# A change to a kernel

A Trainium2 kernel in raw Bass for eight cores. Each change is traced through the code before it is run; then its result is given, and at the end why.

## The inputs

From the reference program:

~~~python
kernel_name = 'mk_conv_attn_hybrid_d2_conv_nhwc256_r4_cf2033'
~~~

The reference program's inputs, by name, type and shape, before any split over the cores:

~~~text
x: float32 [8, 56, 56, 64]
L0_conv_W: float32 [64, 64]
L1_attn_g_ffn1: float32 [64]
L1_attn_b_ffn1: float32 [64]
L1_attn_g_mhsa: float32 [64]
L1_attn_b_mhsa: float32 [64]
L1_attn_g_conv: float32 [64]
L1_attn_b_conv: float32 [64]
L1_attn_g_ffn2: float32 [64]
L1_attn_b_ffn2: float32 [64]
L1_attn_g_out: float32 [64]
L1_attn_b_out: float32 [64]
L1_attn_f1_ng: float32 [64]
L1_attn_f1_nb: float32 [64]
L1_attn_f1_w1: float32 [256, 64]
L1_attn_f1_b1: float32 [256]
L1_attn_f1_w2: float32 [64, 256]
L1_attn_f1_b2: float32 [64]
L1_attn_f2_ng: float32 [64]
L1_attn_f2_nb: float32 [64]
L1_attn_f2_w1: float32 [256, 64]
L1_attn_f2_b1: float32 [256]
L1_attn_f2_w2: float32 [64, 256]
L1_attn_f2_b2: float32 [64]
L1_attn_a_ng: float32 [64]
L1_attn_a_nb: float32 [64]
L1_attn_qkv_w: float32 [192, 64]
L1_attn_qkv_b: float32 [192]
L1_attn_rel_w: float32 [4, 16]
L1_attn_out_w: float32 [64, 64]
L1_attn_out_b: float32 [64]
L1_attn_c_ng: float32 [64]
L1_attn_c_nb: float32 [64]
L1_attn_pw1_w: float32 [128, 64]
L1_attn_pw1_b: float32 [128]
L1_attn_dw_w: float32 [64, 31]
L1_attn_dw_b: float32 [64]
L1_attn_bn_g: float32 [64]
L1_attn_bn_b: float32 [64]
L1_attn_pw2_w: float32 [64, 64]
L1_attn_pw2_b: float32 [64]
L1_ffn_gate_w: float32 [64, 16]
L1_ffn_gate_b: float32 [16]
L1_ffn_w1: float32 [16, 64, 128]
L1_ffn_w2: float32 [16, 64, 128]
L1_ffn_w3: float32 [16, 128, 64]
~~~

## The kernel

This version passes the check below. Parts that the changes do not touch are left out, as marked.

~~~python
from contextlib import ExitStack
import math
import numpy as np
import concourse.bass as bass
from concourse import mybir
from concourse.alu_op_type import AluOpType as ALU
ACT = mybir.ActivationFunctionType
AX = mybir.AxisListType
F32 = mybir.dt.float32
F16 = mybir.dt.float16
U32 = mybir.dt.uint32
ds = bass.ds
NCORES, SIDE, C = 8, 56, 64
T = SIDE * SIDE
HALF = T // 2
NCH = 4
CH = HALF // NCH
# ... lines 18 to 22 left out
HEADS, HD = 4, 16
# ... lines 24 to 29 left out
ATILE, HTILE = 128, 64
QT = AW // ATILE
assert AT0[NAC] == T and AWIDTHS[0] % HTILE == 0 and all(w % ATILE == 0 for w in AWIDTHS[1:])
FK = 2
FB = 2 * FK
TAPS = 31
PAD = TAPS // 2
EXPERTS, HID = 16, 128
TRIG0, NTRIG = C, 32
ONE_ROW = TRIG0 + 24
FEAT = TRIG0 + NTRIG
# ... lines 41 to 57 left out
EPS = 1e-5
LN_T, LN_F1, LN_MHSA, LN_A, LN_CONV, LN_C, LN_FFN2, LN_F2, LN_OUT, LN_T2 = range(10)
def build(nc, x, tables, trig, iota, sel, params, dw, w_conv, w_f1u, w_f1d, w_f2u, w_f2d,
          wqk, wv, wo, w_pw1, w_pw2, w_gate, b_gate, w_e1, w_e2, w_e3, out):
    with ExitStack() as ctx:
# ... lines 63 to 73 left out
        f1u, f1d = sb("f1u", [128, FB, 128]), sb("f1d", [128, FK, C])
        f2u, f2d = sb("f2u", [128, FB, 128]), sb("f2d", [128, FK, C])
# ... lines 76 to 78 left out
        CS = {n: cscaled[:, i, :] for i, n in enumerate(("ffn1", "mhsa", "conv", "ffn2"))}
        shift = sb("shift", [C, FEAT])
# ... lines 81 to 83 left out
        e3 = sb("e3", [128, EXPERTS, C])
        sel16 = sb("sel16", [128, EXPERTS // 2, 128], F16)
        xt = sb("xt", [TOK, NHT, 128])
        X = sb("X", [128, HALF])
        U = sb("U", [128, HALF])
        G = sb("G", [128, HALF])
        Z = sb("Z", [128, HALF])
        Z2 = sb("Z2", [128, HALF])
        XHL = sb("XHL", [128, 2, T], F16)
        OS = XHL[:, :, :].rearrange("p a t -> p (a t)").bitcast(F32)
        QB = sb("QB", [128, HEADS, T], F16)
# ... lines 95 to 100 stand in the diff
        hall = sb("hall", [128, T])
        hS, QP = hall[0:FEAT, :], hall[:, :].bitcast(F16).rearrange("p (e t) -> p e t", e=2)
# ... lines 103 to 114 left out
        FA = prf[:, 0:2 * FB * CH].rearrange("p (a f n) -> p a f n", a=2, f=FB)
# ... lines 116 to 120 left out
        CI, CX = [prf[:, k * (HALF + 2 * PAD):(k + 1) * (HALF + 2 * PAD)] for k in range(2)]
        SWAPS = [slice(CH * c + 2 * PAD if c else 0, CH * (c + 1) + 2 * PAD) for c in range(NCH)]
# ... lines 123 to 130 left out
        QM = prf[:, 2 * FB * CH:2 * FB * CH + HEADS * AWIDTHS[0] // 2].bitcast(F16).rearrange("p (h n) -> p h n", h=HEADS)
# ... lines 132 to 140 left out
        ps = ctx.enter_context(nc.psum_tensor("ps", [128, 8, 512], F32))
# ... lines 142 to 144 left out
        def isem(name):
            return sem(name)
        x_turned, x_copied = isem("x_turned"), isem("x_copied")
        gn_stat, gn_step, gn_mean, gn_var, gn_sd, gn_done = [
            isem(n) for n in ("gn_stat", "gn_step", "gn_mean", "gn_var", "gn_sd", "gn_done")]
        gsq_ready, nrm_ready, nclip_ready, nsd_ready, ninv_ready, xn_ready = [
            isem(n) for n in ("gsq_ready", "nrm_ready", "nclip_ready", "nsd_ready", "ninv_ready", "xn_ready")]
        dup_ready, hi_ready, lo_ready = isem("dup_ready"), isem("hi_ready"), isem("lo_ready")
        t_ready, t_copied = isem("t_ready"), isem("t_copied")
        sim_ready, relu_ready, simsq_ready, y_part, y_added = [
            isem(n) for n in ("sim_ready", "relu_ready", "simsq_ready", "y_part", "y_added")]
        cen_ready, csq_ready, var_ready, sd_ready, rstd_ready, norm_ready = [
            isem(n) for n in ("cen_ready", "csq_ready", "var_ready", "sd_ready", "rstd_ready", "norm_ready")]
        log_kept, cen_kept, scale_kept, u_scaled = isem("log_kept"), isem("cen_kept"), isem("scale_kept"), isem("u_scaled")
        up_ready, silu_ready, down_ready, u_ready = isem("up_ready"), isem("silu_ready"), isem("down_ready"), isem("u_ready")
        feat_ready, qk_ready, qk_hi, qk_copied, low_ready, v_ready, v_copied, v_zeroed = [
            isem(n) for n in ("feat_ready", "qk_ready", "qk_hi", "qk_copied", "low_ready", "v_ready", "v_copied", "v_zeroed")]
        qm_zeroed, qm_ready, lone_set, qp_ready = isem("qm_zeroed"), isem("qm_ready"), isem("lone_set"), isem("qp_ready")
        high_landed, low_landed = isem("high_landed"), isem("low_landed")
        st_ready, exp_ready, o_part, o_copied = [isem(n) for n in ("st_ready", "exp_ready", "o_part", "o_copied")]
        max_ready, mstep, mrow_ready, mq_ready = [isem(n) for n in ("max_ready", "mstep", "mrow_ready", "mq_ready")]
        max_read = [isem("max_read_even"), isem("max_read_odd")]
        den_ready, lden_ready, rden_ready, on_ready, proj_ready = [
            isem(n) for n in ("den_ready", "lden_ready", "rden_ready", "on_ready", "proj_ready")]
        glu_ready, sig_ready, ci_ready, halo_ready, tap_done, swap_ready, half_added, pec_ready, conv_ready, act_ready, pw2_ready = [
            isem(n) for n in ("glu_ready", "sig_ready", "ci_ready", "halo_ready", "tap_done", "swap_ready", "half_added", "pec_ready", "conv_ready", "act_ready", "pw2_ready")]
        gate_ready, tanh_ready = isem("gate_ready"), isem("tanh_ready")
        route_step = [isem("route_step_first"), isem("route_step_rest")]
        tok_ready, tok_copied = isem("tok_ready"), isem("tok_copied")
        h_ready, gsilu_ready, hid_ready, eo_ready, scaled_ready, sum_done, fin_ready, fin_added = [
            isem(n) for n in ("h_ready", "gsilu_ready", "hid_ready", "eo_ready", "scaled_ready", "sum_done", "fin_ready", "fin_added")]
        dp_zeroed, dp_turned, dp_copied, spread_ready, spread_copied = [
            isem(n) for n in ("dp_zeroed", "dp_turned", "dp_copied", "spread_ready", "spread_copied")]
        shift_added, out_added = isem("shift_added"), isem("out_added")
# ... lines 179 to 185 left out
        def tb(name):
            return tab[:, TAB[name], :]
        def pc(name, n=128):
            return par[0:n, PCOL[name]:PCOL[name] + 1]
        def hcol(c):
            return slice(c * CH, (c + 1) * CH)
        def act_power(act, n, ready, logs, powers, src, dst, bias, power, count, scale=1.0):
            for c in range(count + 1):
                if c < count:
                    ready(c)
                    act.activation(SD[:, hcol(c % NCH)], src(c), ACT.Ln, bias=bias, scale=scale).then_inc(logs, 1)
# ... lines 197 to 204 left out
        with nc.Block() as block:
# ... lines 206 to 235 left out
            def _(pe):
                def supports(first, end):
                    for i, (j, p, m, h, lo) in enumerate(pieces[:end]):
                        if i >= first:
                            mm = pe.matmul(ps[p:p + m, j // TB, C * (j % TB):C * (j % TB) + C], G[:, lo:lo + m],
# ... lines 241 to 250 left out
                pe.matmul(ps[:, 4, 0:1], tb("gnmix"), gn[:, 0:1], start=True, stop=True).then_inc(gn_mean, 1)
                pe.wait_ge(gn_step, 4)
                pe.matmul(ps[:, 5, 0:1], tb("gnmix"), gn[:, 4:5], start=True, stop=True).then_inc(gn_var, 1)
# ... lines 254 to 256 left out
                for c in range(NCH):
                    pe.wait_ge(gsq_ready, c + 1)
                    pe.matmul(ps[:, 4 + c, 0:CH], tb("sum"), SQ[:, hcol(c)], start=True, stop=True).then_inc(nrm_ready, 1)
                supports(*SUPPORTS_AT[1])
                for u in range(2 * NCH):
                    c, h = u // 2, u % 2
# ... lines 263 to 271 stand in the diff
                for dst, src in first_loads:
                    act.dma_start(dst, src).then_inc(first_loaded, 16)
                act.preload_act_table_set(LN_EXP)
                for k in range(NB):
                    cols, n = bank_cols(k)
                    act.wait_ge(x_turned, k + 1)
                    act.activation(X[:, cols], ps[:, k, 0:n], ACT.Copy).then_inc(x_copied, 1)
                act.wait_ge(gn_var, 1)
                act.wait_ge(eps_made, 2)
                act.activation(gn[:, 5:6], ps[:, 5, 0:1], ACT.Ln, bias=pc("eps5")).then_inc(gn_sd, 1)
                act.wait_ge(gn_sd, 1)
                act.activation(gn[:, 6:7], gn[:, 5:6], ACT.Exp, scale=-0.5).then_inc(gn_sd, 1)
                for c in range(NCH):
                    act.wait_ge(gn_done, c + 1)
                    act.activation(SQ[:, hcol(c)], G[:, hcol(c)], ACT.Square).then_inc(gsq_ready, 1)
                act_power(act, 0, lambda c: act.wait_ge(nclip_ready, c + 1), nsd_ready, ninv_ready,
                          lambda c: SQ[:, hcol(c)], RS, 0.0, -0.5, NCH)
                for u in range(2 * NCH):
                    c, h = u // 2, u % 2
                    act.wait_ge(dup_ready, u + 1)
                    act.activation(XHL[:, 0, HALF * h + CH * c:HALF * h + CH * (c + 1)], ps[:, 4 + u % 4, 0:CH], ACT.Copy).then_inc(hi_ready, 1)
# ... lines 293 to 302 left out
            def _(dve):
                dve.memset(pc("eps5"), EPS).then_inc(eps_made, 1)
                dve.memset(pc("eps_sq"), EPS * EPS).then_inc(eps_made, 1)
# ... lines 306 to 333 left out
        with nc.Block() as block:
# ... lines 335 to 399 left out
            def _(pool):
                done = [0]
                def step(ins):
# ... lines 403 to 410 left out
                    step(pool.tensor_scalar(w, tb("center"), pc(f"g_{n}"), None, ALU.mult))
# ... lines 412 to 453 left out
            def _(dve):
                for n in range(NSIM):
# ... lines 456 to 458 left out
                    dve_square(dve, n)
# ... lines 460 to 512 stand in the diff
                        for h in range(2):
                            mm = pe.matmul(ps[64 * h:64 * h + 64, ffn_bank(c - 1) + DOWN_BANK, 0:CH], down[:, k, :], FA[:, (c - 1) % 2, FK * h + k, :],
                                           start=(k == 0), stop=(k == FK - 1))
                    mm.then_inc(down_ready, 1)
        def act_ffn(act, f, bias):
# ... lines 518 to 532 stand in the diff
            return slice(AT0[m], AT0[m] + AWIDTHS[m])
        def full_tiles(m):
# ... lines 535 to 549 left out
        def pe_max_step(pe, m, p):
            g = steps_before(m) + p
            kc, n = divmod(p, steps_per_kc(m))
            keys, bank = slice(QC * kc, QC * (kc + 1)), 3 + 2 * (g % 2)
# ... lines 554 to 556 left out
            def operands(h, queries):
# ... lines 558 to 568 left out
            else:
                for h in range(HEADS):
                    half = slice(HTILE * (h % 2), HTILE * (h % 2 + 1))
# ... lines 572 to 591 left out
        def pe_max_rows(pe, m, bank):
            pe.wait_ge(mstep, m * 4 + 4)
            for h in range(HEADS):
# ... lines 595 to 598 left out
                if half_tile(m):
                    half = slice(HTILE * (h % 2), HTILE * (h % 2 + 1))
# ... lines 601 to 603 left out
        def act_max_rows(act, m, bank):
            act.wait_ge(mrow_ready, m + 1)
            for h in range(HEADS):
                act.activation(QB[MROW:MROW + 2, h, chunk(m)], ps[32 * h:32 * h + 2, bank, 0:AWIDTHS[m]], ACT.Copy).then_inc(mq_ready, 1)
        with nc.Block() as block:
# ... lines 609 to 611 left out
            assert QKBANK[0] != VBANK[(VGROUPS - 1) % 2]
            PER_KC = steps_per_kc(0)
            assert AWIDTHS[0] <= QC
            @block.tensor
            def _(pe):
                def project(i):
                    pe.wait_ge(norm_ready, NCH * LN_A + min((QC * (i + 1) - 1) // CH + 1, NCH))
                    for part in range(2):
# ... lines 620 to 622 left out
                        pe.matmul(ps[:, QKBANK[part], 0:QC], wqk_sb[:, part, :], hS[:, QC * i:QC * (i + 1)],
                                  start=True, stop=True).then_inc(qk_ready, 1)
                def project_values(g):
                    if g >= 2:
                        pe.wait_ge(v_copied, g - 1)
# ... lines 628 to 638 stand in the diff
                pe.wait_ge(qm_ready, HEADS)
                for kc in range(NQC):
                    pe.wait_ge(qk_hi, 2 * (kc + 1))
                    for n in range(PER_KC):
# ... lines 643 to 645 left out
                        for g, step in enumerate(VALUES_AFTER):
                            if step == PER_KC * kc + n:
# ... lines 648 to 651 left out
            def _(act):
                def copy_values(k):
                    act.wait_ge(v_ready, k + 1)
                    n = min(4, KT - 4 * k)
# ... lines 656 to 672 stand in the diff
                        bank = ps[:, QKBANK[part], 0:QC]
                        act.wait_ge(qk_ready, u + 1)
# ... lines 675 to 678 left out
                for k in range(VGROUPS):
                    copy_values(k)
# ... lines 681 to 702 stand in the diff
                dve.wait_ge(qm_zeroed, 1)
                for h in range(HEADS):
                    rows = slice(SCORE_ROWS * h, SCORE_ROWS * (h + 1))
# ... lines 706 to 709 left out
            def scatter(queue, dst, k, src, landed):
                for h in range(HEADS):
                    queue.dma_start(dst[SCORE_ROWS * k:SCORE_ROWS * (k + 1), h, :],
                                    src[SCORE_ROWS * h:SCORE_ROWS * (h + 1), :]).then_inc(landed, 16)
            @block.gpsimd
            def _(pool):
                pool.memset(QM[:, :, :], 0.0).then_inc(qm_zeroed, 1)
                pool.memset(V[0:KDUP, KT - 1, :], 0.0).then_inc(v_zeroed, 1)
                for u in range(2 * NQC):
                    cols = slice(QC * (u // 2), QC * (u // 2 + 1))
# ... lines 720 to 723 left out
                for dst, k, src in ((KB, 1, LO4[1]), (QB, 2, LO4[0])):
# ... lines 725 to 847 left out
        with nc.Block() as block:
# ... lines 849 to 911 left out
            def pe_experts(pe, i, first):
                for e in range(EXPERTS):
                    pe.wait_ge(hid_ready, i * EXPERTS + e + 1)
                    s = hidden_slot(i, e)
                    if first and e == 2:
                        pe.wait_ge(lo_ready, 4 * NCH - 2)
# ... lines 918 to 924 left out
                    if e == 2 and first:
                        pe.wait_ge(lo_ready, 4 * NCH)
# ... lines 927 to 944 left out
                act.wait_ge(scaled_ready, i * PAIRS + (q + 1))
                act.activation(DB[:, q % 2, :], ps[:, 7, 0:QC], ACT.Copy).then_inc(spread_copied, 1)
# ... lines 947 to 955 stand in the diff
                        mm = pe.matmul(ps[0:TOK, GATE_BANK[group], EXPERTS * n:EXPERTS * (n + 1)], XHL[:, part, TOK * n:TOK * (n + 1)], gate16[:, :],
                                       start=(part == 0), stop=(part == 1))
# ... lines 958 to 974 left out
            def dve_scale(dve, i, q):
# ... lines 976 to 981 left out
                dve.tensor_tensor(TM[:, q % 2, :] if q else OF, DB[:, q % 2, :], ps[:, 6, 0:QC], ALU.mult).then_inc(scaled_ready, 1)
            def dve_finish(dve, i):
                dve.wait_ge(fin_ready, i + 2)
                o = OUT[:, ds(i * TC, TC), :]
                dve.tensor_tensor(o, ps[0:TOK, 7, 0:TC * C].rearrange("p (t c) -> p t c", c=C), o, ALU.add).then_inc(fin_added, 1)
            def dve_experts(dve, i, first, route=None):
                for e in range(EXPERTS):
                    dve.wait_ge(gsilu_ready, i * EXPERTS + (e + 1))
                    dve.wait_ge(eo_ready, i * PAIRS + (e // 2 + 1))
                    dve.tensor_tensor(HB[:, e % NH, :], SL[:, e % NH, :], ps[:, 2 * hidden_slot(i, e) + 1, 0:QC], ALU.mult).then_inc(hid_ready, 1)
# ... lines 992 to 998 left out
            def pool_sums(pool, i):
                for q in range(1, PAIRS - (i == NQC - 1)):
                    pool.wait_ge(sum_done, i * (PAIRS - 1) + (q + 1))
                    pool.wait_ge(scaled_ready, i * PAIRS + (q + 3))
                    pool.tensor_tensor(OF, OF, TM[:, q % 2, :], ALU.add).then_inc(sum_done, 1)
            @block.tensor
            def _(pe):
                def pe_pw2(c):
                    pe.wait_ge(act_ready, c + 1)
                    pe.matmul(ps[:, c, 0:CH], pw2_sb[:, :], Z[:, hcol(c)], start=True, stop=True).then_inc(pw2_ready, 1)
                def project(u):
                    c, h = u // 2, u % 2
                    pe.wait_ge(on_ready, u + 1)
                    pe.matmul(ps[64 * h:64 * h + 64, 4 + c, 0:CH], wo_sb[:, :], Z[:, hcol(u % 4)], start=True, stop=True).then_inc(proj_ready, 1)
                for u in range(2 * NCH):
# ... lines 1014 to 1016 left out
                    pe.matmul(ps[:, u % 4, 0:CH], tb("headsum"), OS[:, HALF * h + CH * c:HALF * h + CH * (c + 1)], start=True, stop=True).then_inc(den_ready, 1)
                    if u >= 3 and u % 2:
                        project(u - 3)
# ... lines 1020 to 1027 stand in the diff
                        mm = pe.matmul(ps[:, 4 * k + c, 0:CH], pw1_sb[:, k, :], Z2[:, hcol(c)], start=True, stop=True)
                    mm.then_inc(glu_ready, 1)
                pe.wait_ge(halo_ready, 4)
                pe.wait_ge(ci_ready, NCH)
                for c in range(NCH):
# ... lines 1033 to 1035 left out
                    for k in range(0, PE_TAPS, 2):
                        for row in range(2):
                            rows = slice(C * row, C * (row + 1))
                            for swapped in range(2):
                                out_half = 1 - row if swapped else row
                                tap, src = k + swapped, CX if swapped else CI
                                mm = pe.matmul(ps[C * out_half:C * (out_half + 1), 4 + 2 * (c % 2) + row, 0:CH], dwdiag[rows, tap, :],
                                               src[rows, CH * c + tap:CH * (c + 1) + tap], start=(k == 0), stop=(k == PE_TAPS - 2))
                    mm.then_inc(pec_ready, 1)
                    if c == 2:
                        pe_pw2(0)
# ... lines 1047 to 1066 stand in the diff
                    pe_experts(pe, i, False)
                pe_spread(pe, NQC - 1, PAIRS - 1)
# ... lines 1069 to 1071 left out
            def _(act):
                act.preload_act_table_set(LN_EXP)
                def inverse(u):
                    act.wait_ge(den_ready, u + 1)
# ... lines 1076 to 1083 stand in the diff
                act.wait_ge(halo_ready, 4)
                act.wait_ge(ci_ready, NCH)
                for cols in SWAPS:
                    for row in range(2):
                        act.activation(CX[C * row:C * (row + 1), cols], CI[C * (1 - row):C * (2 - row), cols], ACT.Copy).then_inc(swap_ready, 1)
                for c in range(NCH):
# ... lines 1090 to 1101 stand in the diff
                act.preload_act_table(ACT.Silu)
                act_tanh(act, 0)
# ... lines 1104 to 1108 left out
            def _(dve):
                def route(group, stage):
# ... lines 1111 to 1115 left out
                    if stage == "logits":
                        dve.wait_ge(gate_ready, group + 1)
                        dve.tensor_tensor(LG[:, g, :], ps[0:TOK, GATE_BANK[group], EXPERTS * g.start:EXPERTS * g.stop].rearrange("p (n e) -> p n e", e=EXPERTS),
                                          wide(gateb[0:TOK, :].unsqueeze(1)), ALU.add).then_inc(done, 1)
                    elif stage in ("max0", "max1"):
# ... lines 1121 to 1134 left out
                    elif stage == "weights":
                        dve.wait_ge(tanh_ready, group + 1)
                        for k, half in enumerate((0.5, -0.5)):
                            dve.tensor_scalar(gw[:, 2 + k, g], gw[:, 1, g], half, 0.5, ALU.mult, ALU.add).then_inc(done, 1)
                        dve.wait_ge(done, 7)
                        for k, dst in enumerate((DP, OH)):
                            dve.tensor_tensor(dst[:, g, :], wide(iota_sb[0:TOK, :].unsqueeze(1)), wide(topf[:, g, k:k + 1]), ALU.is_equal).then_inc(done, 1)
                    elif stage == "products":
                        for k, dst in enumerate((DP, OH)):
                            dve.wait_ge(done, 8 + k)
                            dve.tensor_tensor(dst[:, g, :], dst[:, g, :], wide(gw[:, 2 + k, g].unsqueeze(2)), ALU.mult).then_inc(done, 1)
                    else:
                        dve.wait_ge(done, 11)
                        dve.tensor_tensor(DP[:, g, :], DP[:, g, :], OH[:, g, :], ALU.add).then_inc(done, 1)
# ... lines 1149 to 1153 left out
                def add_projection(c):
                    dve.wait_ge(proj_ready, 2 * c + 2)
                    dve.scalar_tensor_tensor(U[:, hcol(c)], ps[:, 4 + c, 0:CH], pc("out_b"), U[:, hcol(c)], ALU.add, ALU.add).then_inc(u_ready, 1)
                for u in range(2 * NCH):
# ... lines 1158 to 1161 left out
                    dve.tensor_tensor(Z[:, hcol(u % 4)], OS[:, HALF * h + CH * c:HALF * h + CH * (c + 1)], SQ[:, hcol(u % 4)], ALU.mult).then_inc(on_ready, 1)
                    if u >= 5 and u % 2:
# ... lines 1164 to 1171 stand in the diff
                    dve.wait_ge(sig_ready, c + 1)
                    dve.scalar_tensor_tensor(CI[:, PAD + CH * c:PAD + CH * (c + 1)], ps[:, c, 0:CH], pc("pw1_ba"), SQ[:, hcol(c)], ALU.add, ALU.mult).then_inc(ci_ready, 1)
                dve.wait_ge(ci_ready, NCH)
                dve.tensor_copy(CI[0:64, PAD + HALF:], CI[64:128, PAD:2 * PAD]).then_inc(halo_ready, 1)
                dve.tensor_copy(CI[64:128, 0:PAD], CI[0:64, HALF:HALF + PAD]).then_inc(halo_ready, 1)
# ... lines 1177 to 1181 left out
                def tap(pair, n):
                    k = PE_TAPS + n
                    for c in (2 * pair, 2 * pair + 1):
                        cols = slice(CH * c + k, CH * (c + 1) + k)
                        if n == 0:
                            dve.tensor_scalar(G[:, hcol(c)], CI[:, cols], dw_sb[:, k:k + 1], None, ALU.mult).then_inc(tap_done, 1)
                        else:
                            dve.wait_ge(tap_done, taps_done(pair, n - 1) - (c % 2 == 0))
                            dve.scalar_tensor_tensor(G[:, hcol(c)], CI[:, cols], dw_sb[:, k:k + 1], G[:, hcol(c)], ALU.mult, ALU.add).then_inc(tap_done, 1)
                def add_tensor_taps(c):
                    dve.wait_ge(pec_ready, c + 1)
                    dve.wait_ge(tap_done, taps_done(c // 2, DVE_TAPS - 1))
                    dve.tensor_tensor(G[:, hcol(c)], ps[:, 4 + 2 * (c % 2), 0:CH], G[:, hcol(c)], ALU.add).then_inc(half_added, 1)
                    dve.wait_ge(half_added, c + 1)
                    dve.tensor_tensor(G[:, hcol(c)], ps[:, 5 + 2 * (c % 2), 0:CH], G[:, hcol(c)], ALU.add).then_inc(conv_ready, 1)
                def add_pw2(c):
                    dve.wait_ge(pw2_ready, c + 1)
                    dve.scalar_tensor_tensor(U[:, hcol(c)], ps[:, c, 0:CH], pc("pw2_b"), U[:, hcol(c)], ALU.add, ALU.add).then_inc(u_ready, 1)
# ... lines 1200 to 1207 left out
                add_pw2(0)
                add_pw2(1)
# ... lines 1210 to 1224 stand in the diff
                    dve.tensor_tensor(XHL[:, 1, cols], ps[:, 4 + u % 4, 0:CH], XHL[:, 0, cols], ALU.subtract).then_inc(lo_ready, 1)
                    for stage in ROUTE_AFTER_DUP.get(u, ()):
# ... lines 1227 to 1231 left out
                dve_finish(dve, NQC - 1)
            @block.gpsimd
# ... lines 1234 to 1240 stand in the diff
                    pool_sums(pool, i)
            @block.sync
            def _(sp):
                for i in range(NQC):
                    sp.wait_ge(fin_added, i + 2)
                    tiles = slice(TC * i, TC * (i + 1))
# ... lines 1247 to 1252 left out
def _tables():
    p = np.arange(128)
    half, ch = p // C, p % C
    same_half = half[:, None] == half[None, :]
    t = np.zeros((128, len(TABLES), 128), np.float32)
    t[:, TAB["ident"]] = np.eye(128)
    t[:, TAB["center"]] = np.eye(128) - same_half / C
# ... lines 1260 to 1281 left out
def _layout(d):
# ... lines 1283 to 1290 left out
    def up(w):
# ... lines 1292 to 1325 left out
    conv = np.asarray(d["L0_conv_W"])
# ... lines 1327 to 1349 left out
~~~

## The check

Each version is built for the chip and then run in the instruction-level simulator with its race detector on. The run must end, and the outputs must be finite and agree with the reference within bounds. A version can fail by a data race, a semaphore race, a deadlock, NaN or inf, wrong values, a read of memory that it has not written, or a refusal by the build. The simulator fills memory that was never written with NaN and refuses most reads of bytes that still belong to an earlier tile.

## Change 1, to the kernel above

~~~diff
--- before.py
+++ after.py
@@ -95,6 +95,7 @@
         KB = sb("KB", [128, HEADS, T], F16)
         DPX = QB[0:TOK, 0:2, :].rearrange("p h t -> p (h t)")[:, 0:NTT * 128].rearrange("p (n e) -> p n e", e=128)
         DPT = QB[:, 2, :]
+        CE = QB[:, 0, :].bitcast(F32)
         SQ = QB[:, 1, :].bitcast(F32)
         SD = QB[:, 2, :].bitcast(F32)
         RS = QB[:, 3, :].bitcast(F32)
@@ -263,9 +264,10 @@
                     if u == 0:
                         pe.wait_ge(gn_done, 1)
                     pe.wait_ge(xn_ready, c + 1)
-                    if u >= 4:
-                        pe.wait_ge(lo_ready, u - 3)
-                    pe.matmul(ps[:, 4 + u % 4, 0:CH], tb(f"dup{h}"), Z[:, hcol(c)], start=True, stop=True).then_inc(dup_ready, 1)
+                    if u >= 4 and h == 0:
+                        pe.wait_ge(lo_ready, u - 2)
+                    half = slice(C * h, C * (h + 1))
+                    pe.matmul(ps[:, 4 + u % 4, 0:CH], tb(f"dup{h}")[half], Z[half, hcol(c)], start=True, stop=True).then_inc(dup_ready, 1)
                 supports(*SUPPORTS_AT[2])
             @block.scalar
             def _(act):
@@ -460,53 +462,90 @@
                     if n == SHIFT_AT + 1:
                         dve_shifts(dve)
                 dve_add(dve, NCH - 1)
-        PE_NORM = "c0 c1 c2 v0 c3 v1 v2 v3".split()
-        ACT_NORM = "s0 s1 s2 l0 s3 e0 l1 e1 l2 e2 l3 e3".split()
-        def pe_norm(pe, n, src, ready=None, base=0, centering=tb("center")):
-            for step in PE_NORM:
-                c = int(step[1])
-                if step[0] == "c":
+        PE_PAIR = "c0 c1 v0 c2 v1 c3 v2 C0 v3 C1 V0 C2 V1 C3 V2 V3".split()
+        ACT_PAIR = "s0 l0 e0 s2 l1 e1 l2 e2 S0 l3 e3 L0 E0 S2 L1 E1 L2 E2 L3 E3".split()
+        DVE_PAIR = "k1 s1 n0 k3 s3 n1 n2 K1 S1 n3 N0 K3 S3 N1 N2 N3".split()
+        def step_of(n, step):
+            return n + step[0].isupper(), step[0].lower(), int(step[1])
+        def pe_norm_pair(pe, n, src, src2, centering2, ready=None, base=0, ready2=None, base2=0):
+            for step in PE_PAIR:
+                m, what, c = step_of(n, step)
+                if what == "c" and m == n:
                     if ready is not None:
                         pe.wait_ge(ready, base + c + 1)
-                    pe.matmul(ps[:, c, 0:CH], centering, src[:, hcol(c)], start=True, stop=True).then_inc(cen_ready, 1)
+                    pe.matmul(ps[:, c, 0:CH], tb("center"), src[:, hcol(c)], start=True, stop=True).then_inc(cen_ready, 1)
+                elif what == "c":
+                    pe.wait_ge(ready2, base2 + c + 1)
+                    pe.matmul(ps[:, c, 0:CH], centering2, src2[:, hcol(c)], start=True, stop=True).then_inc(cen_ready, 1)
                 else:
-                    pe.wait_ge(csq_ready, NCH * n + c + 1)
+                    pe.wait_ge(csq_ready, NCH * m + c + 1)
+                    if m > n:
+                        pe.wait_ge(sd_ready, NCH * n + c + 1)
                     pe.matmul(ps[:, 4 + c, 0:CH], tb("mean"), SQ[:, hcol(c)], start=True, stop=True).then_inc(var_ready, 1)
-        def act_norm(act, n, shift=None, bias="eps5", scale=1.0):
-            for step in ACT_NORM:
-                c = int(step[1])
-                if step[0] == "s":
-                    act.wait_ge(cen_ready, NCH * n + c + 1)
-                    act.activation(SQ[:, hcol(c)], ps[:, c, 0:CH], ACT.Square, **({"bias": pc(shift)} if shift else {})).then_inc(csq_ready, 1)
-                elif step[0] == "l":
-                    act.wait_ge(var_ready, NCH * n + c + 1)
-                    act.activation(SD[:, hcol(c)], ps[:, 4 + c, 0:CH], ACT.Ln, bias=pc(bias), scale=scale).then_inc(sd_ready, 1)
+        def act_square(act, n, c, shift=None):
+            act.wait_ge(cen_ready, NCH * n + c + 1)
+            act.activation(SQ[:, hcol(c)], ps[:, c, 0:CH], ACT.Square, **({"bias": pc(shift)} if shift else {})).then_inc(csq_ready, 1)
+        def act_log(act, n, c, bias="eps5", scale=1.0):
+            act.wait_ge(var_ready, NCH * n + c + 1)
+            act.activation(SD[:, hcol(c)], ps[:, 4 + c, 0:CH], ACT.Ln, bias=pc(bias), scale=scale).then_inc(sd_ready, 1)
+        def act_rstd(act, n, c):
+            act.wait_ge(sd_ready, NCH * n + c + 1)
+            act.activation(RS[:, hcol(c)], SD[:, hcol(c)], ACT.Exp, scale=-0.5).then_inc(rstd_ready, 1)
+        def act_norm_pair(act, n, shift=None):
+            for step in ACT_PAIR:
+                m, what, c = step_of(n, step)
+                if what == "l":
+                    act_log(act, m, c)
+                elif what == "e":
+                    act_rstd(act, m, c)
                 else:
-                    act.wait_ge(sd_ready, NCH * n + c + 1)
-                    act.activation(RS[:, hcol(c)], SD[:, hcol(c)], ACT.Exp, scale=-0.5).then_inc(rstd_ready, 1)
+                    act_square(act, m, c, shift if m > n else None)
+        def dve_keep(dve, n, c, dst, shift=None):
+            dve.wait_ge(cen_ready, NCH * n + c + 1)
+            if shift:
+                dve.tensor_scalar(dst[:, hcol(c)], ps[:, c, 0:CH], pc(shift), None, ALU.add).then_inc(cen_kept, 1)
+            else:
+                dve.tensor_copy(dst[:, hcol(c)], ps[:, c, 0:CH]).then_inc(cen_kept, 1)
+        def kept_by(n, c):
+            return NCH + 2 * (n - 1) + (c + 1) // 2 if n else c + 1
+        def dve_square_kept(dve, n, c, src):
+            dve.wait_ge(cen_kept, kept_by(n, c))
+            dve.tensor_tensor(SQ[:, hcol(c)], src[:, hcol(c)], src[:, hcol(c)], ALU.mult).then_inc(csq_ready, 1)
         def dve_norm_chunk(dve, n, dst, c, shift=None):
             dve.wait_ge(rstd_ready, NCH * n + c + 1)
-            if shift:
+            if c % 2:
+                dve.wait_ge(cen_kept, kept_by(n, c))
+                dve.tensor_tensor(dst[:, hcol(c)], CE[:, hcol(c)], RS[:, hcol(c)], ALU.mult).then_inc(norm_ready, 1)
+            elif shift:
                 dve.scalar_tensor_tensor(dst[:, hcol(c)], ps[:, c, 0:CH], pc(shift), RS[:, hcol(c)], ALU.add, ALU.mult).then_inc(norm_ready, 1)
             else:
                 dve.tensor_tensor(dst[:, hcol(c)], ps[:, c, 0:CH], RS[:, hcol(c)], ALU.mult).then_inc(norm_ready, 1)
-        def dve_norm(dve, n, dst, shift=None):
-            for c in range(NCH):
-                dve_norm_chunk(dve, n, dst, c, shift)
+        def dve_norm_pair(dve, n, dst, dst2, shift):
+            for step in DVE_PAIR:
+                m, what, c = step_of(n, step)
+                if what == "k":
+                    dve_keep(dve, m, c, CE, shift if m > n else None)
+                elif what == "s":
+                    dve_square_kept(dve, m, c, CE)
+                elif m == n:
+                    dve_norm_chunk(dve, n, dst, c)
+                else:
+                    dve_norm_chunk(dve, m, dst2, c, shift)
         def ffn_bank(c):
             return 4 * ((c + 1) % 2)
         def pe_ffn(pe, f, n, up, down):
             for c in range(NCH + 1):
                 if c < NCH:
                     pe.wait_ge(norm_ready, NCH * n + c + 1)
-                    for k in range(FB):
+                    for k in UP_ORDER:
+                        half = slice(C * (k // FK), C * (k // FK + 1))
                         if c == 0:
-                            pe.wait_ge(sd_ready, NCH * n + k + 1)
+                            pe.wait_ge(sd_ready, NCH * n + min(k + 2, NCH))
                         elif c == 1:
                             pe.wait_ge(norm_ready, NCH * n + max(k, c) + 1)
                         elif k == DOWN_BANK:
                             pe.wait_ge(u_ready, FFN_U[f] + c - 1)
-                        pe.matmul(ps[:, ffn_bank(c) + k, 0:CH], up[:, k, :], Z2[:, hcol(c)], start=True, stop=True).then_inc(up_ready, 1)
+                        pe.matmul(ps[:, ffn_bank(c) + k, 0:CH], up[half, k, :], Z2[half, hcol(c)], start=True, stop=True).then_inc(up_ready, 1)
                 if c >= 1:
                     pe.wait_ge(silu_ready, NCH * f + c)
                     for k in range(FK):
@@ -518,15 +557,17 @@
             for c in range(NCH):
                 if c >= 2:
                     act.wait_ge(down_ready, NCH * f + c - 1)
-                for k in range(FB):
-                    act.wait_ge(up_ready, FB * (NCH * f + c) + k + 1)
+                for n, k in enumerate(UP_ORDER):
+                    act.wait_ge(up_ready, FB * (NCH * f + c) + n + 1)
                     a = act.activation(FA[:, c % 2, k, :], ps[:, ffn_bank(c) + k, 0:CH], ACT.Silu, bias=pc(f"{bias}_{k % FK}"))
                 a.then_inc(silu_ready, 1)
         def dve_ffn(dve, f, bias):
             for c in range(NCH):
                 dve.wait_ge(down_ready, NCH * f + c + 1)
                 dve.scalar_tensor_tensor(U[:, hcol(c)], ps[:, ffn_bank(c) + DOWN_BANK, 0:CH], pc(bias), U[:, hcol(c)], ALU.add, ALU.add).then_inc(u_ready, 1)
+        UP_ORDER = [FK * h + k for k in range(FK) for h in range(2)]
         DOWN_BANK = FB - 1
+        assert UP_ORDER[-1] == DOWN_BANK
         FFN_U = [0, 3 * NCH]
         PROJ_U, CONV_U = NCH, 2 * NCH
         def chunk(m):
@@ -628,11 +669,9 @@
                     for j in range(4 * g, min(4 * g + 4, KT)):
                         mm = pe.matmul(ps[:, VBANK[g % 2], 128 * (j % 4):128 * (j % 4) + 128], hS[:, key0(j):key0(j) + 128], wv_sb[:, :], start=True, stop=True)
                     mm.then_inc(v_ready, 1)
-                pe_norm(pe, LN_T, X)
-                pe_norm(pe, LN_F1, Z, cen_kept, 0, CS["ffn1"])
+                pe_norm_pair(pe, LN_T, X, Z, CS["ffn1"], ready2=norm_ready)
                 pe_ffn(pe, 0, LN_F1, f1u, f1d)
-                pe_norm(pe, LN_MHSA, U, u_ready, 0)
-                pe_norm(pe, LN_A, Z, norm_ready, NCH * LN_MHSA, CS["mhsa"])
+                pe_norm_pair(pe, LN_MHSA, U, Z, CS["mhsa"], u_ready, 0, norm_ready, NCH * LN_MHSA)
                 project(0)
                 project(1)
                 pe.wait_ge(norm_ready, NCH * (LN_A + 1))
@@ -656,17 +695,24 @@
                     m = KDUP if n == 1 else 0
                     act.activation(V[m:128, 4 * k:4 * k + n, :], ps[m:128, VBANK[k % 2], 0:128 * n].rearrange("p (j n) -> p j n", n=128), ACT.Copy).then_inc(v_copied, 1)
                 act.preload_act_table_set(LN_EXP)
-                act_norm(act, LN_T, bias="eps_sq", scale=1.0 + EPS)
-                for c in range(NCH):
-                    act.activation(G[:, hcol(c)], ps[:, 4 + c, 0:CH], ACT.Ln, bias=pc("eps5")).then_inc(log_kept, 1)
-                act_norm(act, LN_F1, "cb_ffn1")
+                for step in ACT_PAIR:
+                    m, what, c = step_of(LN_T, step)
+                    if what == "e":
+                        act_rstd(act, m, c)
+                    elif what == "s":
+                        act_square(act, m, c, "cb_ffn1" if m == LN_F1 else None)
+                    elif m == LN_F1:
+                        act_log(act, m, c)
+                    else:
+                        act.wait_ge(var_ready, NCH * m + c + 1)
+                        act.activation(G[:, hcol(c)], ps[:, 4 + c, 0:CH], ACT.Ln, bias=pc("eps5")).then_inc(log_kept, 1)
+                        act_log(act, m, c, "eps_sq", 1.0 + EPS)
                 for c in range(NCH):
                     act.wait_ge(log_kept, c + 1)
                     act.activation(G[:, hcol(c)], G[:, hcol(c)], ACT.Exp, scale=-0.5).then_inc(scale_kept, 1)
                 act_ffn(act, 0, "f1_b1")
                 act.preload_act_table_set(LN_EXP)
-                act_norm(act, LN_MHSA)
-                act_norm(act, LN_A, "cb_mhsa")
+                act_norm_pair(act, LN_MHSA, "cb_mhsa")
                 for i in range(NQC):
                     for part in range(2):
                         u = 2 * i + part
@@ -681,22 +727,44 @@
                 act_max_rows(act, 0, QKBANK[0])
             @block.vector
             def _(dve):
-                for c in range(NCH):
-                    dve.wait_ge(rstd_ready, c + 1)
-                    dve.tensor_tensor(Z[:, hcol(c)], ps[:, c, 0:CH], RS[:, hcol(c)], ALU.mult).then_inc(norm_ready, 1)
-                    dve.tensor_copy(U[:, hcol(c)], ps[:, c, 0:CH]).then_inc(cen_kept, 1)
-                dve_norm(dve, LN_F1, Z2, "cb_ffn1")
+                for step in "u0 u1 s1 u2 n0 u3 s3 n1 n2 K1 S1 n3 N0 K3 S3 N1 N2 N3".split():
+                    m, what, c = step_of(LN_T, step)
+                    if what == "u":
+                        dve_keep(dve, m, c, U)
+                    elif what == "k":
+                        dve_keep(dve, m, c, CE, "cb_ffn1")
+                    elif what == "s":
+                        dve_square_kept(dve, m, c, CE if m == LN_F1 else U)
+                    elif m == LN_F1:
+                        dve_norm_chunk(dve, m, Z2, c, "cb_ffn1")
+                    else:
+                        dve.wait_ge(rstd_ready, c + 1)
+                        dve.wait_ge(cen_kept, kept_by(m, c))
+                        dve.tensor_tensor(Z[:, hcol(c)], U[:, hcol(c)], RS[:, hcol(c)], ALU.mult).then_inc(norm_ready, 1)
                 for c in range(NCH):
                     dve.wait_ge(scale_kept, c + 1)
                     dve.wait_ge(cen_kept, c + 1)
                     dve.tensor_tensor(U[:, hcol(c)], U[:, hcol(c)], G[:, hcol(c)], ALU.mult).then_inc(u_scaled, 1)
                 dve.wait_ge(u_scaled, NCH)
                 dve_ffn(dve, 0, "f1_b2")
-                dve_norm(dve, LN_MHSA, Z)
-                for c in range(NCH):
+                for step in DVE_PAIR:
+                    m, what, c = step_of(LN_MHSA, step)
+                    if what == "k":
+                        dve_keep(dve, m, c, CE, "cb_mhsa" if m == LN_A else None)
+                        continue
+                    if what == "s":
+                        dve_square_kept(dve, m, c, CE)
+                        continue
+                    if m == LN_MHSA:
+                        dve_norm_chunk(dve, m, Z, c)
+                        continue
                     dve.wait_ge(rstd_ready, NCH * LN_A + c + 1)
                     for h in range(2):
                         r = slice(64 * h, 64 * h + 64)
+                        if c % 2:
+                            dve.wait_ge(cen_kept, kept_by(LN_A, c))
+                            dve.tensor_tensor(hS[0:64, HALF * h + CH * c:HALF * h + CH * (c + 1)], CE[r, hcol(c)], RS[r, hcol(c)], ALU.mult).then_inc(norm_ready if h else feat_ready, 1)
+                            continue
                         dve.scalar_tensor_tensor(hS[0:64, HALF * h + CH * c:HALF * h + CH * (c + 1)], ps[r, c, 0:CH],
                                                  par[r, PCOL["cb_mhsa"]:PCOL["cb_mhsa"] + 1], RS[r, hcol(c)], ALU.add, ALU.mult).then_inc(norm_ready if h else feat_ready, 1)
                 dve.wait_ge(qk_hi, 1)
@@ -947,9 +1015,9 @@
             def act_tanh(act, group):
                 act.wait_ge(route_step[group], 3)
                 act.activation(gw[:, 1, ROUTED[group]], gw[:, 0, ROUTED[group]], ACT.Tanh, scale=0.5).then_inc(tanh_ready, 1)
-            DUPS = [(0, 0), (1, 0), (0, 1), (1, 1), (2, 0), (2, 1), (3, 0), (3, 1)]
-            GATED = 5
-            ROUTE_AFTER_DUP = {4: ("logits",), 5: ("max0", "max1"), 6: ("index0", "index1"), 7: ("weights", "products", "operands")}
+            DUPS = [(c, h) for c in range(NCH) for h in range(2)]
+            GATED = 6
+            ROUTE_AFTER_DUP = {5: ("logits",), 6: ("max0", "max1"), 7: ("index0", "index1", "weights", "products", "operands")}
             def pe_gates(pe, group):
                 for n in range(NTT)[ROUTED[group]]:
                     for part in range(2):
@@ -1020,8 +1088,7 @@
                         project(u - 2)
                 project(2 * NCH - 2)
                 project(2 * NCH - 1)
-                pe_norm(pe, LN_CONV, U, u_ready, PROJ_U)
-                pe_norm(pe, LN_C, Z, norm_ready, NCH * LN_CONV, CS["conv"])
+                pe_norm_pair(pe, LN_CONV, U, Z, CS["conv"], u_ready, PROJ_U, norm_ready, NCH * LN_CONV)
                 for c in range(NCH):
                     pe.wait_ge(norm_ready, NCH * LN_C + c + 1)
                     for k in range(2):
@@ -1047,20 +1114,19 @@
                         pe_pw2(1)
                 pe_pw2(2)
                 pe_pw2(3)
-                pe_norm(pe, LN_FFN2, U, u_ready, CONV_U)
-                pe_norm(pe, LN_F2, Z, norm_ready, NCH * LN_FFN2, CS["ffn2"])
+                pe_norm_pair(pe, LN_FFN2, U, Z, CS["ffn2"], u_ready, CONV_U, norm_ready, NCH * LN_FFN2)
                 pe_ffn(pe, 1, LN_F2, f2u, f2d)
-                pe_norm(pe, LN_OUT, U, u_ready, FFN_U[1])
-                pe_norm(pe, LN_T2, X, out_added, 0)
+                pe_norm_pair(pe, LN_OUT, U, X, tb("center"), u_ready, FFN_U[1], out_added, 0)
                 pe.wait_ge(sd_ready, NCH * (LN_T2 + 1))
                 for u, (c, h) in enumerate(DUPS):
                     pe.wait_ge(norm_ready, NCH * LN_T2 + c + 1)
-                    if u >= 4:
-                        pe.wait_ge(lo_ready, 2 * NCH + u - 3)
+                    if u >= 4 and h == 0:
+                        pe.wait_ge(lo_ready, 2 * NCH + u - 2)
                     if u == GATED:
-                        pe.wait_ge(lo_ready, 2 * NCH + 2)
+                        pe.wait_ge(lo_ready, 2 * NCH + 3)
                         pe_gates(pe, 0)
-                    pe.matmul(ps[:, 4 + u % 4, 0:CH], tb(f"dup{h}"), Z[:, hcol(c)], start=True, stop=True).then_inc(dup_ready, 1)
+                    half = slice(C * h, C * (h + 1))
+                    pe.matmul(ps[:, 4 + u % 4, 0:CH], tb(f"dup{h}")[half], Z[half, hcol(c)], start=True, stop=True).then_inc(dup_ready, 1)
                 pe.wait_ge(route_step[0], 1)
                 pe_experts(pe, 0, True)
                 for i in range(1, NQC):
@@ -1076,8 +1142,7 @@
                     if u >= NCH:
                         act.wait_ge(on_ready, u - NCH + 1)
                 act_power(act, 0, inverse, lden_ready, rden_ready, lambda u: ps[:, u % 4, 0:CH], SQ, 0.0, -1.0, 2 * NCH)
-                act_norm(act, LN_CONV)
-                act_norm(act, LN_C, "cb_conv")
+                act_norm_pair(act, LN_CONV, "cb_conv")
                 for c in range(NCH):
                     act.wait_ge(glu_ready, c + 1)
                     act.activation(SQ[:, hcol(c)], ps[:, 4 + c, 0:CH], ACT.Sigmoid, bias=pc("pw1_bg")).then_inc(sig_ready, 1)
@@ -1090,12 +1155,10 @@
                     act.wait_ge(conv_ready, c + 1)
                     act.activation(Z[:, hcol(c)], G[:, hcol(c)], ACT.Silu, bias=pc("bn_bias"), scale=pc("bn_scale")).then_inc(act_ready, 1)
                 act.preload_act_table_set(LN_EXP)
-                act_norm(act, LN_FFN2)
-                act_norm(act, LN_F2, "cb_ffn2")
+                act_norm_pair(act, LN_FFN2, "cb_ffn2")
                 act_ffn(act, 1, "f2_b1")
                 act.preload_act_table_set(LN_EXP)
-                act_norm(act, LN_OUT)
-                act_norm(act, LN_T2)
+                act_norm_pair(act, LN_OUT)
                 for u, (c, h) in enumerate(DUPS):
                     act.wait_ge(dup_ready, 2 * NCH + u + 1)
                     act.activation(XHL[:, 0, HALF * h + CH * c:HALF * h + CH * (c + 1)], ps[:, 4 + u % 4, 0:CH], ACT.Copy).then_inc(hi_ready, 1)
@@ -1164,8 +1227,7 @@
                         add_projection((u - 5) // 2)
                 for c in range(2, NCH):
                     add_projection(c)
-                dve_norm(dve, LN_CONV, Z)
-                dve_norm(dve, LN_C, Z2, "cb_conv")
+                dve_norm_pair(dve, LN_CONV, Z, Z2, "cb_conv")
                 dve.memset(CI[0:64, 0:PAD], 0.0).then_inc(halo_ready, 1)
                 dve.memset(CI[64:128, PAD + HALF:], 0.0).then_inc(halo_ready, 1)
                 for c in range(NCH):
@@ -1210,15 +1272,20 @@
                 add_tensor_taps(3)
                 add_pw2(2)
                 add_pw2(3)
-                dve_norm(dve, LN_FFN2, Z)
-                dve_norm(dve, LN_F2, Z2, "cb_ffn2")
+                dve_norm_pair(dve, LN_FFN2, Z, Z2, "cb_ffn2")
                 dve_ffn(dve, 1, "f2_b2")
-                for c in range(NCH):
-                    dve_norm_chunk(dve, LN_OUT, Z, c)
-                    dve.wait_ge(norm_ready, NCH * LN_OUT + c + 1)
-                    dve.wait_ge(shift_added, c + 1)
-                    dve.scalar_tensor_tensor(X[:, hcol(c)], Z[:, hcol(c)], pc("g_out"), X[:, hcol(c)], ALU.mult, ALU.add).then_inc(out_added, 1)
-                dve_norm(dve, LN_T2, Z)
+                for step in DVE_PAIR:
+                    m, what, c = step_of(LN_OUT, step)
+                    if what == "k":
+                        dve_keep(dve, m, c, CE)
+                    elif what == "s":
+                        dve_square_kept(dve, m, c, CE)
+                    else:
+                        dve_norm_chunk(dve, m, Z, c)
+                    if what == "n" and m == LN_OUT:
+                        dve.wait_ge(norm_ready, NCH * LN_OUT + c + 1)
+                        dve.wait_ge(shift_added, c + 1)
+                        dve.scalar_tensor_tensor(X[:, hcol(c)], Z[:, hcol(c)], pc("g_out"), X[:, hcol(c)], ALU.mult, ALU.add).then_inc(out_added, 1)
                 for u, (c, h) in enumerate(DUPS):
                     cols = slice(HALF * h + CH * c, HALF * h + CH * (c + 1))
                     dve.wait_ge(hi_ready, 2 * NCH + u + 1)
@@ -1234,7 +1301,7 @@
             def _(pool):
                 for c in range(NCH):
                     pool.tensor_scalar(X[:, hcol(c)], X[:, hcol(c)], pc("b_out"), None, ALU.add).then_inc(shift_added, 1)
-                pool.wait_ge(var_ready, NCH * (LN_T2 + 1))
+                pool.wait_ge(norm_ready, NCH * (LN_T2 + 1))
                 pool.memset(DPX[:, :, :], 0.0).then_inc(dp_zeroed, 1)
                 pool.wait_ge(dp_zeroed, 1)
                 for i in range(0, NQC):
~~~

### Trace

1. The hunks in order.
- Line 95: adds `CE = QB[:, 0, :].bitcast(F32)`, head 0 of QB, 1568 fp32 columns and no new space.
- First block: dup matmuls contract 64 rows, and the `lo_ready` waits thin out to even u.
- Norm helpers: PE_PAIR, ACT_PAIR and DVE_PAIR interleave two norms. Squares of odd chunks go to the vector engine. Semaphores cen_ready, csq_ready, cen_kept, sd_ready, rstd_ready and norm_ready are involved, with banks 0-3 for centred values and 4-7 for variances.
- FFN: UP_ORDER is 0, 2, 1, 3, with half-row operands.
- Third block: LN_T with LN_F1 uses its own vector step list; LN_MHSA is paired with LN_A.
- Fifth block: DUPS order, GATED 6, the route table, three more norm pairs, and the pool's wait before the DPX memset.

2. Is CE legal and large enough? QB has T = 3136 fp16 per head, which is 1568 fp32, equal to HALF. `hcol(3)` ends at 1568. SQ, SD and RS hold heads 1 to 3, so CE does not overlap them. Only odd chunks are read from CE, and `k1`/`k3` and `K1`/`K3` write those. The shape is sound.

3. Dup matmuls in the first block. u=4 waits `lo_ready` 2, which frees banks 4 and 5 for u=4 and 5. u=6 waits 4, freeing banks 6 and 7. Neighbouring u use different row halves but also different banks, so two row tiles do not meet in one bank. Operands `tb(f"dup{h}")[half]` and `Z[half, ...]` start on the same partition. The table contents are left out; a dup matrix for half h plausibly has rows only in that half.

4. FFN order. At c=0 the banks are 4 to 7: k=0 waits `sd_ready` 4n+2, k=2 waits 4n+4, and both cover bank 4+k, since the log of chunk k is counted at k+1. At c=1 the banks are 0 to 3: k=2 waits norm 3, k=1 waits 2, k=3 waits 4. Odd chunks left PSUM at the keep before their norm. `DOWN_BANK` is last in the order, as the assert says. ACT walks the same order as `up_ready` counts. This closes.

5. cen_kept. For n=0 the increments are u0 to u3, so `kept_by(0, c)` = c+1. For n=1 chunk 1 gives 4+0+1 = 5 and chunk 3 gives 6. For n=2 chunk 1 gives 7. All increments come from the vector engine in order, so these waits have one meaning each.

6. cen_ready, var_ready and norm_ready. The tensor engine issues c0 c1 c2 c3 C0 C1 C2 C3 in rising order, and v likewise. The vector list ends its first norm (n3) before N0, so norm counts 1 to 8 match chunk order. C0 waits norm 1 of LN_T, and n0 depends on rstd, var and csq. V0 waits both csq and `sd_ready, NCH * n + c + 1`, so bank 4 has been read by the log. In LN_T the extra log into G precedes act_log on the same ACT queue, so that sd count also covers it.

7. Can csq_ready be read as one ordered stream? It has two incrementing engines now. ACT runs `act_square(act, m, c, ...)` only for s0 and s2, ending in `.then_inc(csq_ready, 1)`. The vector engine runs `dve_square_kept` for s1 and s3, ending in `.then_inc(csq_ready, 1)`. The reader is `pe.wait_ge(csq_ready, NCH * m + c + 1)`.

8. First trips, LN_T. The tensor engine issues c0 and c1, then v0 waits csq ≥ 1. ACT s0 waits cen ≥ 1, after `preload_act_table_set` in ACT's queue. The vector engine does u0, u1 (cen ≥ 2), then s1 after cen_kept ≥ 2. Nothing in u0, u1 or s1 waits for anything ACT does, so s1's increment can be the one that makes csq 1. v0 is then let through to read `SQ[:, hcol(0)]`, while ACT may not have written it. c1 is issued before v0, so the tensor engine's own order does not hold s1 back either.

9. Middle trip: v2 waits csq ≥ 3. s3 needs cen 4, and c3 is issued before v2. s2 is ACT's. With s0 and s1 counted, either s2 or s3 can supply the third increment. In ACT_PAIR s2 stands after `s0 l0 e0`, with e0 waiting for the log, while the vector engine goes on through u2, n0, u3, s3; n0 waits for e0 but not for s2. So the third increment is ambiguous too. Values 2 and 4 need all earlier squares of their pair and are unambiguous.

10. Last trip, the LN_OUT/LN_T2 pair: V0 waits csq ≥ 4·LN_T2+1. S0 (ACT) and S1 (vector) wait cen for C0 and C1, and C1 is issued before V0. The same ambiguity stands. The added `sd_ready` wait speaks of the first norm's log, not of S0.

11. Bank use by two readers. In LN_T, u0 is `dve.tensor_copy(U..., ps[:, 0, 0:CH])` after cen 1, and ACT s0 reads the same bank 0 after cen 1, with no wait between them. The Trainium skill's PSUM page says reads against reads from two engines on one bank and quadrant collide. The same holds for u2 and s2 on bank 2. In the generic DVE_PAIR only odd banks are kept, and their squares come from SBUF, so that pairing avoids it. This is a second fault on its own, provided the detector counts two reads.

12. Remaining places. In LN_A, CE is read by the odd-chunk norms like RS in head 3, which was already read that late; the copy destinations around line 675 are left out. In the fifth block, the waits at u=4, 6 match the banks by the count of step 3. The pool's wait on norm_ready NCH·(LN_T2+1) covers the last reads of CE, SQ and RS in QB before DPX is zeroed.

13. Weighing. The csq_ready counter mixes unordered increments from ACT and the vector engine, and the v0 and v2 waits can be met by either one. That is structural, occurs in every pair, and its consequence is an unordered read of SQ. The bank 0 read pair in LN_T is close to it in time but depends on read-read being reported. The forecast is a semaphore race on csq_ready at the first pair; a data race report is the nearest alternative.

Verdict before the run: it fails with a semaphore race (chance of passing: 8 in 100).

### Result

The version failed with a data race.

~~~text
PsumBankConflict: PSUM bank conflict (core 0): Activation READ(ps) and the earlier DVE READ(ps) both use PSUM bank 0, partitions 0-31, and nothing orders them: the earlier instruction is DVE instruction #139 and engine Activation is only synchronized with DVE instructions through #138.
Prior Instruction I-2545 : DVE TensorCopy wait:S[cen_ready]>=1 out=[dt.float32@U_set:[[1568, 128], [1, 392]]] in=[dt.float32@ps_set:[[4096, 128], [1, 392]]]  update:S[cen_kept]++1
Current Instruction I-2341 : ACT Activation wait:S[cen_ready]>=1 out=[dt.float32@QB_set+1568:[[6272, 128], [1, 392]]] in=[dt.float32@ps_set:[[4096, 128], [1, 392]], 0, 1, 0] func=ActivationFunctionType.Square  update:S[csq_ready]++1
~~~

## Trying a fix

Step 11 found this: DVE TensorCopy I-2545 is u0 and ACT Square I-2341 is s0, both behind only cen_ready>=1 on bank 0; u2/s2 repeat it. A cen_kept wait must order ACT. Steps 7-10's csq_ready ambiguity needs separate counters.

~~~diff
--- before.py
+++ after.py
@@ -158,4 +158,5 @@
             isem(n) for n in ("cen_ready", "csq_ready", "var_ready", "sd_ready", "rstd_ready", "norm_ready")]
         log_kept, cen_kept, scale_kept, u_scaled = isem("log_kept"), isem("cen_kept"), isem("scale_kept"), isem("u_scaled")
+        osq_ready = isem("osq_ready")
         up_ready, silu_ready, down_ready, u_ready = isem("up_ready"), isem("silu_ready"), isem("down_ready"), isem("u_ready")
         feat_ready, qk_ready, qk_hi, qk_copied, low_ready, v_ready, v_copied, v_zeroed = [
@@ -479,5 +480,5 @@
                     pe.matmul(ps[:, c, 0:CH], centering2, src2[:, hcol(c)], start=True, stop=True).then_inc(cen_ready, 1)
                 else:
-                    pe.wait_ge(csq_ready, NCH * m + c + 1)
+                    pe.wait_ge(osq_ready if c % 2 else csq_ready, 2 * m + c // 2 + 1)
                     if m > n:
                         pe.wait_ge(sd_ready, NCH * n + c + 1)
@@ -511,5 +512,5 @@
         def dve_square_kept(dve, n, c, src):
             dve.wait_ge(cen_kept, kept_by(n, c))
-            dve.tensor_tensor(SQ[:, hcol(c)], src[:, hcol(c)], src[:, hcol(c)], ALU.mult).then_inc(csq_ready, 1)
+            dve.tensor_tensor(SQ[:, hcol(c)], src[:, hcol(c)], src[:, hcol(c)], ALU.mult).then_inc(osq_ready, 1)
         def dve_norm_chunk(dve, n, dst, c, shift=None):
             dve.wait_ge(rstd_ready, NCH * n + c + 1)
@@ -701,4 +702,6 @@
                         act_rstd(act, m, c)
                     elif what == "s":
+                        if m == LN_T:
+                            act.wait_ge(cen_kept, kept_by(m, c))
                         act_square(act, m, c, "cb_ffn1" if m == LN_F1 else None)
                     elif m == LN_F1:
~~~

s0 and s2 now follow u0 and u2; u0 needs neither square and u2 does not need s2, so no cycle forms. Each norm adds two counts to csq_ready from ACT and two to osq_ready from DVE, matching 2 * m + c // 2 + 1. The printed step lists close without deadlock. One extra semaphore, left-out uses of csq_ready, and the half-row weight layouts are the remaining risks; none looks likely to fail. Chance of passing: 82 in 100.

The patched version passed the check.

The pass confirms that the four hunks together meet the check; the patched version was not run on a chip. The `cen_kept` wait cures the reported pair and gives up the overlap of `s0` with `u0` and of `s2` with `u2`. The split counters cure the mixed one and keep the pairing. No run tested either part alone, so the need for the split rests on the code.

## Why change 1 failed

The deciding rule, from the PSUM page of the Trainium skill, is that two engines must not access one bank and quadrant at once, reads included. In the norms before the change, the vector engine read a centred chunk's bank only after `rstd_ready`, which came after ACT's square of that chunk. On a chip the harm comes when the reads overlap: the page measured ScalarE-read with VectorE-read raising the collision error and returning wrong data.

The counter has its own rule: for a wait for at least a count, where every increment adds 1, an increment that the wait did not count is safe only when ordered after the wait, or after the increments that it counted.

The trace in hindsight. Step 11 found the reported pair, yet step 13 ranked it second because it "depends on read-read being reported", although the PSUM page cited in step 11 names reads against reads. The order of events was printed: the first count of `cen_ready` already releases `u0` and `s0`, while the `csq_ready` ambiguity needs `s1`, which stands behind `u1` and its wait for `cen_ready` 2.

The ambiguity of steps 7 to 10 is real in the code, but the failing run stopped before any report of it. The patched version does not have it, since odd squares raise `osq_ready` and the wait selects by `c % 2`.

Step 9 is right about value 3, but its last sentence, that values 2 and 4 are unambiguous, is false. `s2` waits only for `cen_ready` 3 behind `e0`, so `s0` and `s2` can make the count 2 before `s1` has written. `C0` needs only `n0`, which stands before `s3`, so `S0` can supply the fourth increment before `s3` has written.

To carry over. When a change lets a second engine read a matmul result in PSUM, check that some wait orders its read against every other engine's access to the same bank and quadrant, and treat two unordered reads as a conflict. When work on one counter is split between two engines, check for each wait which increments of either engine can meet it.
